# Score pass: order of the spread and transpose work on the tensor engine, and the semaphores that pace the one-hot buffers

A Trainium2 kernel in raw Bass, reviewed for correctness before it was run.

## The reference

~~~python
import numpy as np
import jax
import jax.numpy as jnp
def _softmax(x, axis=-1):
    return jax.nn.softmax(x, axis=axis)
def _gelu(x):
    return jax.nn.gelu(x, approximate=True)
def _silu(x):
    return jax.nn.silu(x)
def _sigmoid(x):
    return jax.nn.sigmoid(x)
def _layernorm(x, axis=-1, eps=1e-05):
    m = jnp.mean(x, axis=axis, keepdims=True)
    v = jnp.var(x, axis=axis, keepdims=True)
    return (x - m) / jnp.sqrt(v + eps)
def _scatter_add(tgt, idx, src, axis=0):
    return tgt.at[idx].add(src)
def _segment_sum(src, seg, n):
    return jax.ops.segment_sum(src, seg, n)
kernel_name = 'mk_gnn_preln_d4_gnn_r8_104db3'
def setup_inputs(seed: int=0):
    np.random.seed(seed)
    _w = jnp.asarray
    def _rec_inputs():
        import jax
        import jax.numpy as jnp
        _gk = jax.random.key(seed)
        x = -0.000202 + 1 * jax.random.normal(jax.random.fold_in(_gk, 1), (6250, 128), jnp.float32)
        _s = jax.random.randint(jax.random.fold_in(_gk, 2), (50000,), 0, 6250, jnp.int32)
        _d = jax.random.randint(jax.random.fold_in(_gk, 3), (50000,), 0, 6250, jnp.int32)
        _loop = jnp.arange(6250, dtype=jnp.int32)
        src = jnp.concatenate([_s, _d, _loop])
        dst = jnp.concatenate([_d, _s, _loop])
        _o = jnp.argsort(dst, stable=True)
        src = src[_o]
        dst = dst[_o]
        edge_weight = jax.random.uniform(jax.random.fold_in(_gk, 13), (106250,), jnp.float32, 0.0, 0.999999)
        return (x, src, dst, edge_weight)
    x, src, dst, edge_weight = _rec_inputs()
    def _L0_gnn_setup():
        import jax, jax.numpy as jnp
        import numpy as np
        N, IN, H, D = (6250, 128, 4, 32)
        HID = H * D
        E = 100000
        key = jax.random.key(seed)
        ks = jax.random.split(key, 16)
        s_in = 1.0 / np.sqrt(IN)
        s_g = 1.0 / np.sqrt(3 * HID)
        inp = {'feat': jax.random.normal(ks[0], (N, IN), jnp.float32), 'src': jax.random.randint(ks[1], (E,), 0, N, jnp.int32), 'dst': jax.random.randint(ks[2], (E,), 0, N, jnp.int32), 'Wq': jax.random.normal(ks[3], (IN, HID), jnp.float32) * s_in, 'bq': jnp.zeros((HID,), jnp.float32), 'Wk': jax.random.normal(ks[4], (IN, HID), jnp.float32) * s_in, 'bk': jnp.zeros((HID,), jnp.float32), 'Wv': jax.random.normal(ks[5], (IN, HID), jnp.float32) * s_in, 'bv': jnp.zeros((HID,), jnp.float32), 'Ws': jax.random.normal(ks[6], (IN, HID), jnp.float32) * s_in, 'bs': jnp.zeros((HID,), jnp.float32), 'Wg': jax.random.normal(ks[7], (3 * HID, 1), jnp.float32) * s_g, 'bg': jnp.zeros((1,), jnp.float32), 'gamma': jnp.ones((HID,), jnp.float32), 'beta': jnp.zeros((HID,), jnp.float32), 'alpha': jnp.asarray(0.25, jnp.float32)}
        return inp
    _L0_gnn_all = _L0_gnn_setup()
    _L0_gnn_in = {k: v for k, v in _L0_gnn_all.items() if k in ('Wq', 'bq', 'Wk', 'bk', 'Wv', 'bv', 'Ws', 'bs', 'Wg', 'bg', 'gamma', 'beta', 'alpha')}
    del _L0_gnn_all
    def _L1_gnn_setup():
        import jax, jax.numpy as jnp
        import numpy as np
        N_NODES = 6250
        N_EDGES = 100000
        IN_CH = 128
        OUT_CH = 128
        MLP_HID = 64
        key = jax.random.key(seed)
        ks = jax.random.split(key, 8)
        x = jax.random.normal(ks[0], (N_NODES, IN_CH), dtype=jnp.float32)
        edge_index = jax.random.randint(ks[1], (2, N_EDGES), 0, N_NODES, dtype=jnp.int64)
        s1 = 1.0 / np.sqrt(2 * IN_CH)
        mlp_w1 = jax.random.uniform(ks[2], (2 * IN_CH, MLP_HID), jnp.float32, -s1, s1)
        mlp_b1 = jax.random.uniform(ks[3], (MLP_HID,), jnp.float32, -s1, s1)
        s2 = 1.0 / np.sqrt(MLP_HID)
        mlp_w2 = jax.random.uniform(ks[4], (MLP_HID, 1), jnp.float32, -s2, s2)
        mlp_b2 = jax.random.uniform(ks[5], (1,), jnp.float32, -s2, s2)
        s3 = 1.0 / np.sqrt(IN_CH)
        conv_w = jax.random.uniform(ks[6], (IN_CH, OUT_CH), jnp.float32, -s3, s3)
        conv_b = jnp.zeros((OUT_CH,), jnp.float32)
        return {'x': x, 'edge_index': edge_index, 'mlp_w1': mlp_w1, 'mlp_b1': mlp_b1, 'mlp_w2': mlp_w2, 'mlp_b2': mlp_b2, 'conv_w': conv_w, 'conv_b': conv_b}
    _L1_gnn_all = _L1_gnn_setup()
    _L1_gnn_in = {k: v for k, v in _L1_gnn_all.items() if k in ('mlp_w1', 'mlp_b1', 'mlp_w2', 'mlp_b2', 'conv_w', 'conv_b')}
    del _L1_gnn_all
    def _L2_gnn_setup():
        import jax, jax.numpy as jnp
        import numpy as np
        N_NODES = 6250
        N_EDGES = 100000
        D = 128
        def gcn_conv(x, edge_index, W, b):
            n = x.shape[0]
            loop = jnp.arange(n)
            row = jnp.concatenate([edge_index[0], loop])
            col = jnp.concatenate([edge_index[1], loop])
            deg = jnp.zeros((n,), dtype=x.dtype).at[col].add(1.0)
            deg_inv_sqrt = jnp.where(deg > 0, jax.lax.rsqrt(deg), 0.0)
            norm = deg_inv_sqrt[row] * deg_inv_sqrt[col]
            h = x @ W
            msg = h[row] * norm[:, None]
            out = jax.ops.segment_sum(msg, col, num_segments=n)
            return out + b
        key = jax.random.key(seed)
        k1, k2, k3, k4 = jax.random.split(key, 4)
        x = jax.random.normal(k1, (N_NODES, D), dtype=jnp.float32)
        edge_index = jax.random.randint(k2, (2, N_EDGES), 0, N_NODES, dtype=jnp.int64)
        scale = 1.0 / np.sqrt(D)
        W1 = jax.random.normal(k3, (D, D), dtype=jnp.float32) * scale
        W2 = jax.random.normal(k4, (D, D), dtype=jnp.float32) * scale
        b1 = jnp.zeros((D,), dtype=jnp.float32)
        b2 = jnp.zeros((D,), dtype=jnp.float32)
        return {'x': x, 'edge_index': edge_index, 'W1': W1, 'b1': b1, 'W2': W2, 'b2': b2}
    _L2_gnn_all = _L2_gnn_setup()
    _L2_gnn_in = {k: v for k, v in _L2_gnn_all.items() if k in ('W1', 'b1', 'W2', 'b2')}
    del _L2_gnn_all
    def _L3_gnn_setup():
        import jax, jax.numpy as jnp
        import numpy as np
        N = 12500
        E = 200000
        IN_F = 128
        OUT_F = 32
        H = 4
        NEG_SLOPE = 0.2
        key = jax.random.key(seed)
        ks = jax.random.split(key, 7)
        x = jax.random.normal(ks[0], (N, IN_F), dtype=jnp.float32)
        edge_index = jax.random.randint(ks[1], (2, E), 0, N, dtype=jnp.int64)
        edge_weight = jax.random.uniform(ks[2], (E,), dtype=jnp.float32)
        gain = np.sqrt(2.0)
        w_bound = gain * np.sqrt(6.0 / (IN_F + OUT_F))
        a_bound = gain * np.sqrt(6.0 / (OUT_F + 1))
        W = jax.random.uniform(ks[3], (H, IN_F, OUT_F), dtype=jnp.float32, minval=-w_bound, maxval=w_bound)
        a_l = jax.random.uniform(ks[4], (H, OUT_F, 1), dtype=jnp.float32, minval=-a_bound, maxval=a_bound)
        a_r = jax.random.uniform(ks[5], (H, OUT_F, 1), dtype=jnp.float32, minval=-a_bound, maxval=a_bound)
        bias = jnp.zeros((H * OUT_F,), dtype=jnp.float32)
        return {'x': x, 'edge_index': edge_index, 'edge_weight': edge_weight, 'W': W, 'a_l': a_l, 'a_r': a_r, 'bias': bias}
    _L3_gnn_all = _L3_gnn_setup()
    _L3_gnn_in = {k: v for k, v in _L3_gnn_all.items() if k in ('W', 'a_l', 'a_r', 'bias')}
    del _L3_gnn_all
    return {'x': x, 'src': src, 'dst': dst, 'edge_weight': edge_weight, 'L0_gnn_Wq': _L0_gnn_in['Wq'], 'L0_gnn_bq': _L0_gnn_in['bq'], 'L0_gnn_Wk': _L0_gnn_in['Wk'], 'L0_gnn_bk': _L0_gnn_in['bk'], 'L0_gnn_Wv': _L0_gnn_in['Wv'], 'L0_gnn_bv': _L0_gnn_in['bv'], 'L0_gnn_Ws': _L0_gnn_in['Ws'], 'L0_gnn_bs': _L0_gnn_in['bs'], 'L0_gnn_Wg': _L0_gnn_in['Wg'], 'L0_gnn_bg': _L0_gnn_in['bg'], 'L0_gnn_gamma': _L0_gnn_in['gamma'], 'L0_gnn_beta': _L0_gnn_in['beta'], 'L0_gnn_alpha': _L0_gnn_in['alpha'], 'L1_gnn_mlp_w1': _L1_gnn_in['mlp_w1'], 'L1_gnn_mlp_b1': _L1_gnn_in['mlp_b1'], 'L1_gnn_mlp_w2': _L1_gnn_in['mlp_w2'], 'L1_gnn_mlp_b2': _L1_gnn_in['mlp_b2'], 'L1_gnn_conv_w': _L1_gnn_in['conv_w'], 'L1_gnn_conv_b': _L1_gnn_in['conv_b'], 'L2_gnn_W1': _L2_gnn_in['W1'], 'L2_gnn_b1': _L2_gnn_in['b1'], 'L2_gnn_W2': _L2_gnn_in['W2'], 'L2_gnn_b2': _L2_gnn_in['b2'], 'L3_gnn_W': _L3_gnn_in['W'], 'L3_gnn_a_l': _L3_gnn_in['a_l'], 'L3_gnn_a_r': _L3_gnn_in['a_r'], 'L3_gnn_bias': _L3_gnn_in['bias']}
def reference(x, src, dst, edge_weight, L0_gnn_Wq, L0_gnn_bq, L0_gnn_Wk, L0_gnn_bk, L0_gnn_Wv, L0_gnn_bv, L0_gnn_Ws, L0_gnn_bs, L0_gnn_Wg, L0_gnn_bg, L0_gnn_gamma, L0_gnn_beta, L0_gnn_alpha, L1_gnn_mlp_w1, L1_gnn_mlp_b1, L1_gnn_mlp_w2, L1_gnn_mlp_b2, L1_gnn_conv_w, L1_gnn_conv_b, L2_gnn_W1, L2_gnn_b1, L2_gnn_W2, L2_gnn_b2, L3_gnn_W, L3_gnn_a_l, L3_gnn_a_r, L3_gnn_bias):
    import jax
    import jax.numpy as jnp
    def _L0_gnn_ref(feat, src, dst, Wq, bq, Wk, bk, Wv, bv, Ws, bs, Wg, bg, gamma, beta, alpha):
        import jax, jax.numpy as jnp
        import numpy as np
        N, IN, H, D = (6250, 128, 4, 32)
        HID = H * D
        E = 100000
        n = feat.shape[0]
        q = (feat @ Wq + bq).reshape(n, H, D)
        k = (feat @ Wk + bk).reshape(n, H, D)
        v = (feat @ Wv + bv).reshape(n, H, D)
        a = jnp.einsum('ehd,ehd->eh', q[src], k[dst]) / jnp.sqrt(jnp.float32(D))
        m = jax.ops.segment_max(a, dst, num_segments=n)
        m = jax.lax.stop_gradient(jnp.where(jnp.isfinite(m), m, 0.0))
        ex = jnp.exp(a - m[dst])
        denom = jax.ops.segment_sum(ex, dst, num_segments=n)
        denom = jnp.where(denom > 0, denom, 1.0)
        sa = ex / denom[dst]
        msg = v[src] * sa[:, :, None]
        agg = jax.ops.segment_sum(msg, dst, num_segments=n).reshape(n, HID)
        skip = feat @ Ws + bs
        g = jax.nn.sigmoid(jnp.concatenate([skip, agg, skip - agg], axis=-1) @ Wg + bg)
        rst = g * skip + (1.0 - g) * agg
        mu = rst.mean(-1, keepdims=True)
        var = rst.var(-1, keepdims=True)
        rst = (rst - mu) * jax.lax.rsqrt(var + 1e-05) * gamma + beta
        rst = jnp.where(rst >= 0, rst, alpha * rst)
        return rst
    def _L1_gnn_ref(x, edge_index, mlp_w1, mlp_b1, mlp_w2, mlp_b2, conv_w, conv_b):
        import jax, jax.numpy as jnp
        import numpy as np
        N_NODES = 6250
        N_EDGES = 100000
        IN_CH = 128
        OUT_CH = 128
        MLP_HID = 64
        n = x.shape[0]
        row, col = (edge_index[0], edge_index[1])
        edge_feat = jnp.concatenate([x[row], x[col]], axis=-1)
        h = jax.nn.gelu(edge_feat @ mlp_w1 + mlp_b1, approximate=False)
        edge_weight = jax.nn.sigmoid(h @ mlp_w2 + mlp_b2)[:, 0]
        loop = jnp.arange(n, dtype=row.dtype)
        row_f = jnp.concatenate([row, loop])
        col_f = jnp.concatenate([col, loop])
        ew_f = jnp.concatenate([edge_weight, jnp.ones((n,), x.dtype)])
        deg = jax.ops.segment_sum(ew_f, col_f, num_segments=n)
        dinv = jnp.where(deg > 0, jax.lax.rsqrt(deg), 0.0)
        norm = dinv[row_f] * ew_f * dinv[col_f]
        xt = x @ conv_w
        msg = xt[row_f] * norm[:, None]
        out = jax.ops.segment_sum(msg, col_f, num_segments=n)
        return out + conv_b
    def _L2_gnn_ref(x, edge_index, W1, b1, W2, b2):
        import jax, jax.numpy as jnp
        import numpy as np
        N_NODES = 6250
        N_EDGES = 100000
        D = 128
        def gcn_conv(x, edge_index, W, b):
            n = x.shape[0]
            loop = jnp.arange(n)
            row = jnp.concatenate([edge_index[0], loop])
            col = jnp.concatenate([edge_index[1], loop])
            deg = jnp.zeros((n,), dtype=x.dtype).at[col].add(1.0)
            deg_inv_sqrt = jnp.where(deg > 0, jax.lax.rsqrt(deg), 0.0)
            norm = deg_inv_sqrt[row] * deg_inv_sqrt[col]
            h = x @ W
            msg = h[row] * norm[:, None]
            out = jax.ops.segment_sum(msg, col, num_segments=n)
            return out + b
        h = gcn_conv(x, edge_index, W1, b1)
        h = gcn_conv(h, edge_index, W2, b2)
        return jax.nn.leaky_relu(h, negative_slope=0.1)
    def _L3_gnn_ref(x, edge_index, edge_weight, W, a_l, a_r, bias):
        import jax, jax.numpy as jnp
        import numpy as np
        N = 12500
        E = 200000
        IN_F = 128
        OUT_F = 32
        H = 4
        NEG_SLOPE = 0.2
        n = x.shape[0]
        row, col = (edge_index[0], edge_index[1])
        Wh = jnp.einsum('ni,hio->hno', x, W)
        e_l = jnp.einsum('hno,ho->hn', Wh, a_l[..., 0])
        e_r = jnp.einsum('hno,ho->hn', Wh, a_r[..., 0])
        e = e_l[:, row] + e_r[:, col]
        e = jax.nn.leaky_relu(e, negative_slope=NEG_SLOPE)
        e = e + jnp.log(jnp.clip(edge_weight, 1e-08, None))[None, :]
        eT = e.T
        e_max = jax.ops.segment_max(eT, col, num_segments=n)
        alpha = jnp.exp(eT - e_max[col])
        alpha_sum = jax.ops.segment_sum(alpha, col, num_segments=n)
        alpha = alpha / (alpha_sum[col] + 1e-08)
        msgs = alpha[:, :, None] * jnp.transpose(Wh, (1, 0, 2))[row]
        out = jax.ops.segment_sum(msgs, col, num_segments=n)
        out = out.reshape(n, -1) + bias
        return out
    edge_index = jnp.stack([src, dst])
    h = jnp.maximum(_layernorm(x, axis=-1), 0.0)
    x = x + _L0_gnn_ref(h, src, dst, L0_gnn_Wq, L0_gnn_bq, L0_gnn_Wk, L0_gnn_bk, L0_gnn_Wv, L0_gnn_bv, L0_gnn_Ws, L0_gnn_bs, L0_gnn_Wg, L0_gnn_bg, L0_gnn_gamma, L0_gnn_beta, L0_gnn_alpha)
    h = jnp.maximum(_layernorm(x, axis=-1), 0.0)
    x = x + _L1_gnn_ref(h, edge_index, L1_gnn_mlp_w1, L1_gnn_mlp_b1, L1_gnn_mlp_w2, L1_gnn_mlp_b2, L1_gnn_conv_w, L1_gnn_conv_b)
    h = jnp.maximum(_layernorm(x, axis=-1), 0.0)
    x = x + _L2_gnn_ref(h, edge_index, L2_gnn_W1, L2_gnn_b1, L2_gnn_W2, L2_gnn_b2)
    h = jnp.maximum(_layernorm(x, axis=-1), 0.0)
    x = x + _L3_gnn_ref(h, edge_index, edge_weight, L3_gnn_W, L3_gnn_a_l, L3_gnn_a_r, L3_gnn_bias)
    return x
_drawn_inputs = setup_inputs
def setup_inputs(seed=0):
    import zlib
    import numpy as np
    out = dict(_drawn_inputs(seed))
    spreads = {'L0_gnn_bq': (0.0, 2.0),
     'L0_gnn_bk': (0.0, 0.8),
     'L0_gnn_bv': (0.0, 0.1),
     'L0_gnn_bs': (0.0, 0.1),
     'L0_gnn_gamma': (1.0, 0.2),
     'L0_gnn_beta': (0.0, 0.1),
     'L1_gnn_conv_b': (0.0, 0.1),
     'L2_gnn_b1': (0.0, 0.1),
     'L2_gnn_b2': (0.0, 0.1),
     'L3_gnn_bias': (0.0, 0.1)}
    factors = {'L1_gnn_mlp_w1': 8.0, 'L1_gnn_mlp_b1': 26.837, 'L1_gnn_mlp_w2': 8.0}
    for name, (base, spread) in spreads.items():
        noise = np.random.default_rng([zlib.crc32(name.encode()), seed]).standard_normal(out[name].shape)
        drawn = base * np.exp(spread * noise) if base else spread * noise
        out[name] = jnp.asarray(drawn.astype(out[name].dtype))
    for name, factor in factors.items():
        out[name] = (out[name] * factor).astype(out[name].dtype)
    return out
~~~

## The kernel before

This version passed the check below.

Parts that the change does not touch are left out, as marked.

~~~python
import concourse.bass as bass
from concourse import mybir
from contextlib import ExitStack
fp32 = mybir.dt.float32
i32 = mybir.dt.int32
ALU = mybir.AluOpType
ACT = mybir.ActivationFunctionType
AX = mybir.AxisListType.X
P = 128
N = 6250
E = 106250
F = 128
H = 4
D = F // H
NB = -(-N // P)
NTAIL = N - (NB - 1) * P
NPAD = NB * P
TB = 8
T = -(-E // (P * 32)) * 32
EP = T * P
BATCHES = T // TB
ROUNDS = BATCHES // 2
ROWS = NPAD + P
GB = 7
GROUPS = NB // GB
CH = 32
CT = T // CH
CE = CT * P
BIG = 1e30
SCALE = 1.0 / float(D) ** 0.5
# ... lines 31 to 47 left out
def gnn_kernel(nc, a, out):
    ctx = ExitStack()
    def sb(name, shape, dt=fp32, where=None):
        return (where or ctx).enter_context(nc.sbuf_tensor(name, shape, dt))
    def ps(where, name, shape):
        return where.enter_context(nc.psum_tensor(name, shape, fp32))
    def sem(where, name):
        s = nc.alloc_semaphore(name)
        where.sems.append(s)
        return s
    def dram(name, shape):
        return nc.dram_tensor(name, shape, fp32, kind="Internal").ap()
# ... lines 60 to 67 left out
    with ctx:
# ... lines 69 to 108 left out
            with nc.Block() as block:
                @block.sync
                def _(sp):
                    sp.dma_start(dst_pt[:], a["dst_pt"]).then_inc(s_in, 16)
                    sp.dma_start(base_all[:], bass.AP(tensor=a["dst_pt"].tensor, offset=0, ap=[[0, P], [1, T]])
                                 ).then_inc(s_in, 16)
                    sp.dma_start(src_idx[:], a["src_pt"]).then_inc(s_in, 16)
                    sp.wait_ge(s_zero, 1)
                    sp.dma_start(x_nat[:, 0:NB - 1, :], a["x"][0:(NB - 1) * P, :].rearrange("(b p) f -> p b f", p=P)
                                 ).then_inc(s_in, 16)
                    sp.dma_start(x_nat[0:NTAIL, NB - 1, :], a["x"][(NB - 1) * P:N, :]).then_inc(s_in, 16)
                    loads = [(w_of["in"][:, k * F:(k + 1) * F], a["L0_gnn_W" + c]) for k, c in enumerate("qvks")]
                    loads += [(b_in[:, k * F:(k + 1) * F], bcast(a["L0_gnn_b" + c], F)) for k, c in enumerate("qvks")]
                    loads += [(w_of["gate"][:, 0:F // 2], a["L1_gnn_mlp_w1"][0:F, :]),
                              (w_of["gate"][:, F // 2:F], a["L1_gnn_mlp_w1"][F:2 * F, :]),
                              (w_of["gate"][:, F:2 * F], a["L1_gnn_conv_w"]),
                              (b_gate[:, F // 2:F], bcast(a["L1_gnn_mlp_b1"], F // 2)),
                              (wg[:].rearrange("p k f -> p (k f)"), bcast(a["L0_gnn_Wg"], 3 * F)),
                              (col[:, 0:1], bcast(a["L1_gnn_mlp_b2"], 1)), (col[:, 1:2], bcast(a["L0_gnn_bg"], 1)),
                              (col[:, 2:3], bcast(a["L0_gnn_alpha"], 1)),
                              (row_of["mlp"][:, 0:F // 2], bcast(a["L1_gnn_mlp_w2"], F // 2)),
                              (row_of["gamma"][:], bcast(a["L0_gnn_gamma"], F)),
                              (row_of["beta"][:], bcast(a["L0_gnn_beta"], F)),
                              (w_of["gcn"][:], a["L2_gnn_W1"]), (row_of["gcn"][:], bcast(a["L1_gnn_conv_b"], F)),
                              (w_of["mid"][:], a["L2_gnn_W2"]), (row_of["mid"][:], bcast(a["L2_gnn_b1"], F)),
                              (row_of["gat"][:], bcast(a["L2_gnn_b2"], F)),
                              (row_of["out"][:], bcast(a["L3_gnn_bias"], F))]
                    loads += [(w_of["gat"][:, h * D:(h + 1) * D], a["L3_gnn_W"][h]) for h in range(H)]
                    sp.wait_ge(s_zero, 1)
                    for to, of in loads:
                        sp.dma_start(to, of).then_inc(s_ld, 16)
                    for k, name in enumerate(("L3_gnn_a_l", "L3_gnn_a_r")):
                        for h in range(H):
                            sp.dma_start(att[h * D:(h + 1) * D, k * H + h:k * H + h + 1], a[name][h]).then_inc(s_att, 16)
                    tabs = (tab_qv, tab_k, tab_a, tab_b, tab_row, tab_wh, tab_er)
                    for t in tabs:
                        sp.dma_start(t[NPAD:ROWS, :], zero[:, 0:t.shape[1]]).then_inc(s_pad, 16)
                    sp.wait_ge(s_ld, 16 * len(loads))
                    sp.wait_ge(s_att, 16 * 2 * H)
                    sp.wait_ge(s_pad, 16 * len(tabs))
                    sp.wait_ge(s_in, 16 * 5)
                @block.gpsimd
                def _(pool):
                    nc.gpsimd.iota(iota[:], [[1, P]], base=0, channel_multiplier=0,
                                   allow_small_or_imprecise_dtypes=True).then_inc(s_io, 1)
                    nc.gpsimd.memset(ident[:], 0.0).then_inc(s_io, 1)
                    pool.wait_ge(s_io, 2)
                    nc.gpsimd.affine_select(out=ident[:], in_=ident[:], compare_op=ALU.not_equal, fill=1.0,
                                            base=0, pattern=[[-1, P]], channel_multiplier=1).then_inc(s_io, 1)
                @block.vector
                def _(dve):
                    nc.vector.memset(x_nat[:, NB - 1, :], 0.0)
                    nc.vector.memset(att[:], 0.0)
                    nc.vector.memset(b_gate[:], 0.0)
                    nc.vector.memset(zero[:], 0.0).then_inc(s_zero, 1)
                    nc.vector.memset(local[:], 0.0)
                    nc.vector.memset(base[:], 0)
                    nc.vector.memset(ones[:], 1.0).then_inc(s_set, 1)
                    dve.wait_ge(s_in, 16 * 5)
                    dve.wait_ge(s_set, 1)
                    nc.vector.tensor_tensor(local[:, 0:T], dst_pt[:], base_all[:], ALU.subtract)
                    nc.vector.tensor_copy(base[0:1, 0:T], dst_pt[0:1, :])
                    dve.wait_ge(s_ld, 16 * 29)
                    nc.vector.tensor_tensor(wgs[:, 0, :], wg[:, 0, :], wg[:, 2, :], ALU.add)
                    nc.vector.tensor_tensor(wgs[:, 1, :], wg[:, 1, :], wg[:, 2, :], ALU.subtract)
                    dve.wait_ge(s_gatT, 1)
                    nc.vector.tensor_copy(gatT[:], pW[:, 0, :]).then_inc(s_gatc, 1)
                    dve.wait_ge(s_wa, 1)
                    nc.vector.tensor_copy(w_of["gat"][:, F:F + 2 * H], pW[:, 1, 0:2 * H])
                @block.tensor
                def _(pe):
                    pe.wait_ge(s_ld, 16 * 29)
                    pe.wait_ge(s_io, 3)
                    nc.tensor.transpose(pW[:, 0, :], w_of["gat"][:, 0:F], ident[:]).then_inc(s_gatT, 1)
                    pe.wait_ge(s_gatc, 1)
                    pe.wait_ge(s_att, 16 * 2 * H)
                    nc.tensor.matmul(pW[:, 1, 0:2 * H], gatT[:], att[:], start=True, stop=True).then_inc(s_wa, 1)
        def onehot(dst, n):
            return nc.vector.tensor_tensor(dst, iota[:].unsqueeze(1).to_broadcast([P, TB, P]),
                                           local[:, bass.ds(n * TB, TB)].unsqueeze(2).to_broadcast([P, TB, P]),
                                           ALU.is_equal)
        def score_pass(layer):
            table, win = {0: (tab_qv, tab_k), 1: (tab_a, tab_b), 3: (tab_wh, tab_er)}[layer]
            RW, WW = table.shape[1], win.shape[1]
            spills = layer != 1
            v0 = F if layer == 0 else 0
            with Phase(nc) as cx:
                L = f"l{layer}_"
                idx = sb(L + "idx", [P, 2 * TB], i32, cx)
                rows = sb(L + "rows", [P, 2 * TB, RW], fp32, cx)
                hot = sb(L + "hot", [P, 2, TB, P], fp32, cx)
                hotT = sb(L + "hotT", [P, 2, TB, P], fp32, cx)
                winr = sb(L + "winr", [P, 2 * TB, WW], fp32, cx)
                pT = ps(cx, L + "pT", [P, TB, P])
                pK = ps(cx, L + "pK", [P, 2, TB, WW])
                s_rows = [sem(cx, L + f"s_rows{b}") for b in range(2)]
                s_win = [sem(cx, L + f"s_win{b}") for b in range(2)]
                s_spill = [sem(cx, L + f"s_spill{b}") for b in range(2)]
                s_idx = sem(cx, L + "s_idx")
                s_used = sem(cx, L + "s_used")
                s_hot = sem(cx, L + "s_hot")
                s_tr = sem(cx, L + "s_tr")
                s_hotT = sem(cx, L + "s_hotT")
                s_dst = sem(cx, L + "s_dst")
                s_chain = sem(cx, L + "s_chain")
                s_ew = sem(cx, L + "s_ew")
                if layer == 1:
                    pre = sb(L + "pre", [P, 2, TB, WW], fp32, cx)
                    act = sb(L + "act", [P, 2, TB, WW], fp32, cx)
                    logit = sb(L + "logit", [P, 2, TB], fp32, cx)
                    lo = sb(L + "lo", [P, 2, TB, P], fp32, cx)
                    hi = sb(L + "hi", [P, 2, TB, 2 * NB], fp32, cx)
                    dst_i = sb(L + "dst_i", [P, T], i32, cx)
                    dst_d = sb(L + "dst_d", [P, T], i32, cx)
                    dlo, dhi = acc[:, 0, 0:T], acc[:, 1, 0:T]
                    zer = sb(L + "zer", [P, P], fp32, cx)
                    pD = ps(cx, L + "pD", [P, 2 * NB])
                    s_dl = sem(cx, L + "s_dl")
                    s_pre = s_used
                    s_act = sem(cx, L + "s_act")
                    s_logit = sem(cx, L + "s_logit")
                    s_edge = sem(cx, L + "s_edge")
                    s_hi = sem(cx, L + "s_hi")
                    s_count = sem(cx, L + "s_count")
                    s_deg = sem(cx, L + "s_deg")
                    s_dend = sem(cx, L + "s_dend")
                    s_sqrt = sem(cx, L + "s_sqrt")
                    s_zer = sem(cx, L + "s_zer")
                if layer == 0:
                    prod = sb(L + "prod", [P, 2, TB, F], fp32, cx)
                if layer == 3:
                    lin = sb(L + "lin", [P, 2, TB, H], fp32, cx)
                    lnw = sb(L + "lnw", [P, T], fp32, cx)
                    s_lin = sem(cx, L + "s_lin")
                    s_lnc = sem(cx, L + "s_lnc")
                    s_lnw = sem(cx, L + "s_lnw")
                with nc.Block() as block:
                    @block.sync
                    def _(sp):
                        if layer == 1:
                            sp.dma_start(dst_i[:], a["dst_pt"]).then_inc(s_dl, 16)
                            sp.sem_inc(s_deg, 2)
                        if layer == 3:
                            sp.dma_start(lnw[:], a["ew_pt"]).then_inc(s_ew, 16)
                        sp.sem_inc(s_dst, 2)
                        for b in range(2):
                            sp.sem_inc(s_spill[b], 16)
                        regs = [sp.alloc_register(L + f"win{u}") for u in range(TB)]
                        def load_windows(n, b):
                            sp.load(regs, base[0:1, bass.ds(n * TB, TB)])
                            sp.wait_ge(s_dst, n + 1)
                            for u in range(TB):
                                at = sp.snap(regs[u], min_val=0, max_val=N)
                                sp.dma_start(winr[:, b * TB + u, :], win[bass.ds(at, P), :]).then_inc(s_win[b], 16)
                        def store_values(n, b, i):
                            sp.wait_ge(s_rows[b], i * (16 * TB) + 16 * TB)
                            sp.dma_start(spill[:, bass.ds(n * TB, TB), :], rows[:, b * TB:(b + 1) * TB, v0:v0 + F]
                                         ).then_inc(s_spill[b], 16)
                        load_windows(0, 0)
                        with sp.Fori(0, ROUNDS) as i:
                            for b in range(2):
                                load_windows(i * 2 + b + 1, 1 - b)
                                if spills:
                                    store_values(i * 2 + b, b, i)
                        if spills:
                            for b in range(2):
                                sp.wait_ge(s_spill[b], 16 * (ROUNDS + 1))
                        sp.wait_ge(s_win[0], 16 * TB * (ROUNDS + 1))
                    @block.gpsimd
                    def _(pool):
                        pool.sem_inc(s_used, 2)
                        with pool.Fori(0, ROUNDS) as i:
                            for b in range(2):
                                pool.wait_ge(s_used, i * 2 + b + 1)
                                if spills:
                                    pool.wait_ge(s_spill[b], i * 16 + 16)
                                nc.gpsimd.tensor_copy(idx[:, b * TB:(b + 1) * TB],
                                                      src_idx[:, bass.ds((i * 2 + b) * TB, TB)]).then_inc(s_idx, 1)
                                pool.wait_ge(s_idx, 1)
                                pool.wait_ge(s_idx, i * 2 + b + 1)
                                for u in range(b * TB, (b + 1) * TB):
                                    nc.gpsimd.indirect_dma_start(
                                        rows[:, u, :], None, table,
                                        bass.IndirectOffsetOnAxis(idx[:, u:u + 1], 0)).then_inc(s_rows[b], 16)
                    @block.tensor
                    def _(pe):
                        def turn(n, b):
                            pe.wait_ge(s_hot, n + 1)
                            for u in range(TB):
                                last = nc.tensor.transpose(pT[:, u, :], hot[:, b, u, :], ident[:])
                            last.then_inc(s_tr, 1)
                        if layer == 1:
                            pe.wait_ge(s_zer, 1)
                            nc.tensor.matmul(pD[:], zer[:], zer[:, 0:2 * NB], start=True, stop=False)
                        def spread(n, b, i):
                            pe.wait_ge(s_win[b], i * (16 * TB) + 16 * TB)
                            pe.wait_ge(s_used, n + 1)
                            for u in range(TB):
                                last = nc.tensor.matmul(pK[:, b, u, :], hotT[:, b, u, :], winr[:, b * TB + u, :],
                                                        start=True, stop=True)
                            last.then_inc(s_dst, 1)
                        def degrees(n, b):
                            pe.wait_ge(s_hi, n + 1)
                            for u in range(TB):
                                last = nc.tensor.matmul(pD[:], lo[:, b, u, :], hi[:, b, u, :], start=False, stop=False)
                            last.then_inc(s_deg, 1)
                        def step(n, b, i):
                            pe.wait_ge(s_hotT, n + 1)
                            turn(n + 1, 1 - b)
                            spread(n, b, i)
                        turn(0, 0)
                        step(0, 0, 0)
                        with pe.Fori(0, ROUNDS - 1) as i:
                            step(i * 2 + 1, 1, i)
                            if layer == 1:
                                degrees(i * 2, 0)
                            step(i * 2 + 2, 0, i + 1)
                            if layer == 1:
                                degrees(i * 2 + 1, 1)
                        step(BATCHES - 1, 1, ROUNDS - 1)
                        if layer == 1:
                            degrees(BATCHES - 2, 0)
                            degrees(BATCHES - 1, 1)
                            nc.tensor.matmul(pD[:], zer[:], zer[:, 0:2 * NB], start=False, stop=True
                                             ).then_inc(s_dend, 1)
                    @block.scalar
                    def _(act_e):
                        def copy_turned(n, b):
                            act_e.wait_ge(s_tr, n + 1)
                            act_e.wait_ge(s_dst, n + 1)
                            nc.scalar.activation(hotT[:, b, 0:4, :], pT[:, 0:4, :], ACT.Copy)
                            nc.scalar.activation(hotT[:, b, 4:8, :], pT[:, 4:8, :], ACT.Copy).then_inc(s_hotT, 1)
                        if layer == 3:
                            act_e.wait_ge(s_lnc, 1)
                            nc.scalar.activation(lnw[:], lnw[:], ACT.Ln).then_inc(s_lnw, 1)
                        copy_turned(0, 0)
                        with act_e.Fori(0, ROUNDS) as i:
                            for b in range(2):
                                n = i * 2 + b
                                copy_turned(n + 1, 1 - b)
                                if layer == 1:
                                    act_e.wait_ge(s_pre, n + 3)
                                    nc.scalar.activation(act[:, b], pre[:, b], ACT.Gelu).then_inc(s_act, 1)
                                    act_e.wait_ge(s_logit, n + 1)
                                    nc.scalar.activation(score[:, bass.ds(n * TB, TB)], logit[:, b], ACT.Sigmoid,
                                                         bias=col[:, 0:1]).then_inc(s_edge, 1)
                        if layer == 1:
                            act_e.wait_ge(s_dend, 2)
                            nc.scalar.activation(dinv[:], dinv[:], ACT.Sqrt).then_inc(s_sqrt, 1)
                    @block.vector
                    def _(dve):
                        if layer == 1:
                            nc.vector.memset(zer[:], 0.0).then_inc(s_zer, 1)
                            dve.wait_ge(s_dl, 16)
                            pc = Chain(dve, s_ew)
                            pc.link(nc.vector.tensor_scalar(dst_d[:], dst_i[:], P - 1, None, ALU.bitwise_and))
                            pc.link(nc.vector.tensor_copy(dlo, dst_d[:]))
                            pc.link(nc.vector.tensor_scalar(dst_d[:], dst_i[:], 7, None, ALU.logical_shift_right))
                            pc.link(nc.vector.tensor_copy(dhi, dst_d[:]))
                        if layer == 3:
                            dve.wait_ge(s_ew, 16)
                            nc.vector.tensor_scalar(lnw[:], lnw[:], 1e-8, None, ALU.max).then_inc(s_lnc, 1)
                            dve.wait_ge(s_lnw, 1)
                        onehot(hot[:, 0], 0).then_inc(s_hot, 1)
                        def meet(n, b, i):
                            rb = rows[:, b * TB:(b + 1) * TB, :]
                            dve.wait_ge(s_dst, n + 2)
                            onehot(hot[:, 1 - b], n + 1).then_inc(s_hot, 1)
                            dve.wait_ge(s_dst, n + 3)
                            dve.wait_ge(s_rows[b], i * (16 * TB) + 16 * TB)
                            if layer == 0:
                                for g in range(2):
                                    nc.vector.tensor_tensor(prod[:, b, 4 * g:4 * g + 4, :], rb[:, 4 * g:4 * g + 4, 0:F],
                                                            pK[:, b, 4 * g:4 * g + 4, :], ALU.mult).then_inc(s_chain, 1)
                                dve.wait_ge(s_chain, 2)
                                dve.wait_ge(s_chain, n * 2 + 2)
                                nc.vector.tensor_reduce(
                                    of_batch(n), prod[:, b].rearrange("p t (h d) -> p t h d", d=D), AX, ALU.add
                                ).then_inc(s_used, 1)
                            if layer == 1:
                                nc.vector.tensor_tensor(pre[:, b], rb, pK[:, b], ALU.add).then_inc(s_pre, 1)
                            if layer == 3:
                                nc.vector.tensor_tensor(lin[:, b], rb[:, :, F:F + H], pK[:, b], ALU.add
                                                        ).then_inc(s_chain, 1)
                                dve.wait_ge(s_chain, n * 2 + 1)
                                nc.vector.scalar_tensor_tensor(lin[:, b], lin[:, b], 0.2, lin[:, b],
                                                               ALU.mult, ALU.max).then_inc(s_chain, 1)
                                dve.wait_ge(s_chain, n * 2 + 2)
                                nc.vector.tensor_tensor(
                                    of_batch(n), lin[:, b],
                                    lnw[:, bass.ds(n * TB, TB)].unsqueeze(2).to_broadcast([P, TB, H]), ALU.add
                                ).then_inc(s_used, 1)
                        def mlp_out(n, b):
                            dve.wait_ge(s_act, n + 1)
                            nc.vector.tensor_tensor(act[:, b], act[:, b],
                                                    row_of["mlp"][:, 0:WW].unsqueeze(1).to_broadcast([P, TB, WW]), ALU.mult
                                                    ).then_inc(s_chain, 1)
                            dve.wait_ge(s_chain, n + 1)
                            nc.vector.tensor_reduce(logit[:, b], act[:, b], AX, ALU.add).then_inc(s_logit, 1)
                        def degree_operands(n, b):
                            dve.wait_ge(s_deg, n + 1)
                            nc.vector.tensor_tensor(
                                lo[:, b], iota[:].unsqueeze(1).to_broadcast([P, TB, P]),
                                dlo[:, bass.ds(n * TB, TB)].unsqueeze(2).to_broadcast([P, TB, P]), ALU.is_equal)
                            nc.vector.tensor_tensor(
                                hi[:, b, :, NB:2 * NB], iota[:, 0:NB].unsqueeze(1).to_broadcast([P, TB, NB]),
                                dhi[:, bass.ds(n * TB, TB)].unsqueeze(2).to_broadcast([P, TB, NB]),
                                ALU.is_equal).then_inc(s_count, 1)
                            dve.wait_ge(s_edge, n + 1)
                            dve.wait_ge(s_count, n + 1)
                            nc.vector.tensor_tensor(
                                hi[:, b, :, 0:NB], hi[:, b, :, NB:2 * NB],
                                score[:, bass.ds(n * TB, TB)].unsqueeze(2).to_broadcast([P, TB, NB]),
                                ALU.mult).then_inc(s_hi, 1)
                        if layer == 1:
                            meet(0, 0, 0)
                            mlp_out(0, 0)
                            with dve.Fori(0, ROUNDS - 1) as i:
                                meet(i * 2 + 1, 1, i)
                                degree_operands(i * 2, 0)
                                mlp_out(i * 2 + 1, 1)
                                meet(i * 2 + 2, 0, i + 1)
                                degree_operands(i * 2 + 1, 1)
                                mlp_out(i * 2 + 2, 0)
                            meet(BATCHES - 1, 1, ROUNDS - 1)
                            degree_operands(BATCHES - 2, 0)
                            mlp_out(BATCHES - 1, 1)
                            degree_operands(BATCHES - 1, 1)
                        else:
                            with dve.Fori(0, ROUNDS) as i:
                                for b in range(2):
                                    meet(i * 2 + b, b, i)
                        if layer == 1:
                            dve.wait_ge(s_dend, 1)
                            nc.vector.tensor_scalar(dinv[:], pD[:], 1.0, None, ALU.add).then_inc(s_dend, 1)
                            dve.wait_ge(s_sqrt, 1)
                            nc.vector.reciprocal(dinv[:], dinv[:])
        def softmax(layer):
            scale, eps = (SCALE, 0.0) if layer == 0 else (1.0, 1e-8)
            with Phase(nc) as cx:
                L = f"x{layer}_"
                dchunk = sb(L + "dchunk", [P, CE + 2], i32, cx)
                room = acc[:].rearrange("p k n -> p (k n)")
                same = room[:, 0:CE + 1]
                brk = room[:, CE + 1:2 * CE + 2]
                lg = sb(L + "lg", [P, CE], fp32, cx)
                fw = room[:, 2 * CE + 2:3 * CE + 2]
                bw = sb(L + "bw", [P, CE], fp32, cx)
                whole = sb(L + "whole", [P, 2], fp32, cx)
                rowg = sb(L + "rowg", [1, 2, P], fp32, cx)
                rowp = sb(L + "rowp", [1, 2, P], fp32, cx)
                carry = sb(L + "carry", [1, 4, P + 1], fp32, cx)
                init = sb(L + "init", [P, 4], fp32, cx)
                pB = ps(cx, L + "pB", [P, CT, P])
                pR = ps(cx, L + "pR", [P, 4 * P])
                s_dc = sem(cx, L + "s_dc")
                s_turn = sem(cx, L + "s_turn")
                s_lg = sem(cx, L + "s_lg")
                s_whole = sem(cx, L + "s_whole")
                s_rowg = sem(cx, L + "s_rowg")
                s_end = sem(cx, L + "s_end")
                s_row = sem(cx, L + "s_row")
                s_car = sem(cx, L + "s_car")
                s_init = sem(cx, L + "s_init")
                s_c = sem(cx, L + "s_c")
                s_exp = sem(cx, L + "s_exp")
                s_diff = sem(cx, L + "s_diff")
                s_w = sem(cx, L + "s_w")
                s_back = sem(cx, L + "s_back")
                by_chunk = score[:].rearrange("p (q j) -> p j q", j=CT)
                ends = [(fw, CE - 1), (bw, 0), (fw, CE - 1), (bw, 0)]
                with nc.Block() as block:
                    @block.sync
                    def _(sp):
                        for h in range(H):
                            sp.dma_start(dchunk[h * CH:(h + 1) * CH, :],
                                         bass.AP(tensor=a["dst_line"].tensor, offset=0, ap=[[CE, CH], [1, CE + 2]])
                                         ).then_inc(s_dc, 16)
                        sp.wait_ge(s_dc, 16 * H)
                    @block.tensor
                    def _(pe):
                        for j in range(CT):
                            last = nc.tensor.transpose(pB[:, j, :], by_chunk[:, j], ident[:])
                        last.then_inc(s_turn, 1)
                        pe.wait_ge(s_whole, 1)
                        for k in range(2):
                            last = nc.tensor.matmul(pR[0:1, k * P:(k + 1) * P], whole[:, k:k + 1], ident[:],
                                                    start=True, stop=True)
                        last.then_inc(s_rowg, 1)
                        for k, (buf, at) in enumerate(ends):
                            pe.wait_ge(s_end, k + 1)
                            nc.tensor.matmul(pR[0:1, 2 * P:3 * P], buf[:, at:at + 1], ident[:], start=True, stop=True
                                             ).then_inc(s_row, 1)
                            pe.wait_ge(s_car, k + 1)
                            o = k % 2
                            nc.tensor.matmul(pR[:, 3 * P:3 * P + 1], carry[0:1, k, o:o + P], ones[:],
                                             start=True, stop=True).then_inc(s_init, 1)
                        pe.wait_ge(s_w, 1)
                        for j in range(CT):
                            last = nc.tensor.transpose(pB[:, j, :], lg[:, j * P:(j + 1) * P], ident[:])
                        last.then_inc(s_back, 1)
                    @block.scalar
                    def _(act_e):
                        act_e.wait_ge(s_turn, 1)
                        for j in range(0, CT, 4):
                            m = min(4, CT - j)
                            last = nc.scalar.activation(lg[:, j * P:(j + m) * P].rearrange("p (j e) -> p j e", e=P),
                                                        pB[:, j:j + m, :], ACT.Copy)
                        last.then_inc(s_lg, 1)
                        act_e.wait_ge(s_diff, 1)
                        nc.scalar.activation(lg[:], lg[:], ACT.Exp, scale=scale).then_inc(s_exp, 1)
                        act_e.wait_ge(s_back, 1)
                        for j in range(0, CT, 4):
                            m = min(4, CT - j)
# ... lines 523 to 562 left out
        def aggregate(name, weights, gather):
            with Phase(nc) as cx:
                L = name + "_"
# ... lines 566 to 586 left out
                with nc.Block() as block:
                    @block.gpsimd
                    def _(pool):
                        pool.sem_inc(s_wrow, 2)
                        if not gather:
                            with pool.Fori(0, ROUNDS) as i:
# ... lines 593 to 633 left out
                    def _(dve):
# ... lines 635 to 641 left out
                        def add_windows(n, b):
                            dve.load(regs, base[0:1, bass.ds(n * TB, TB)])
                            dve.wait_ge(s_sum, n + 3)
                            for u in range(TB):
                                at = dve.snap(regs[u], min_val=0, max_val=N)
                                dve.wait_ge(s_add, n * TB + u + 1)
                                nc.vector.tensor_tensor(acc[:, u % 2, bass.ds(at, P)], acc[:, u % 2, bass.ds(at, P)],
                                                        pA[:, b, u, :], ALU.add).then_inc(s_add, 1)
                        dve.sem_inc(s_sum, 2)
                        nc.vector.memset(acc[:], 0.0).then_inc(s_add, 2)
                        prepare(0, 0, 0)
# ... lines 653 to 660 left out
        def node_phase(kind):
# ... lines 662 to 666 left out
            SW = {"in": 3 * F, "gate": F, "gat": F + 2 * H}.get(kind, 1)
            RING = 4
            with Phase(nc) as cx:
                L = kind + "_"
# ... lines 671 to 720 left out
                with nc.Block() as block:
                    @block.sync
                    def _(sp):
                        sp.sem_inc(s_st[0], 16)
                        sp.sem_inc(s_st[1], 16)
                        sp.sem_inc(s_ht, 2)
                        sp.sem_inc(s_hT, 1)
                        sp.sem_inc(s_mm, GB)
                        sp.sem_inc(s_sums, 1)
                        sp.sem_inc(s_read, 1)
                        sp.sem_inc(s_ev, RING)
                        def store(g, b, i):
                            if kind == "out":
# ... lines 734 to 837 left out
                    def _(dve):
# ... lines 839 to 856 left out
                        def first(g, b):
# ... lines 858 to 885 left out
                            if kind in ("gcn", "mid", "gat"):
# ... lines 887 to 894 left out
                                if kind == "mid":
                                    dve.wait_ge(s_read, g + 2)
                                    dve.sem_inc(s_h, 1)
                                    return
                                dve.wait_ge(s_read, g + 2)
                                if kind == "gat":
                                    c.link(nc.vector.scalar_tensor_tensor(tmp[:], tmp[:], 0.1, tmp[:], ALU.mult, ALU.max))
                            if kind == "out":
                                nc.vector.tensor_tensor(xi, agg, over_blocks(row_of["out"][:]), ALU.add).then_inc(s_x, 1)
                                dve.wait_ge(s_x, g + 1)
                                dve.sem_inc(s_read, 1)
                                return
                            if kind != "in":
# ... lines 908 to 968 left out
_WEIGHTS = ['L0_gnn_Wq', 'L0_gnn_bq', 'L0_gnn_Wk', 'L0_gnn_bk', 'L0_gnn_Wv', 'L0_gnn_bv', 'L0_gnn_Ws', 'L0_gnn_bs',
# ... lines 970 to 972 left out
def kernel(**inputs):
# ... lines 974 to 991 left out
    args = {n: nc.dram_tensor("in_" + n, v.shape, _mybir.dt.from_np(v.dtype), kind="ExternalInput").ap()
            for n, v in arrays.items()}
    out = nc.dram_tensor("out_0", (N, F), _mybir.dt.float32, kind="ExternalOutput").ap()
# ... lines 995 to 998 left out
~~~

## The change

In each score pass the tensor engine now issues `spread(n)` as soon as `hotT` of batch n is ready, and transposes the next batch's one-hot afterwards. The window product therefore no longer waits for the next one-hot to be built. The vector engine frees a `hot` half by waiting for the transposes that read it (`s_tr`) instead of a later product (`s_dst`). `s_tr` starts at one so that the first trip needs no special case, and the scalar engine's wait on it moves up by one.

~~~diff
--- before.py
+++ after.py
@@ -250,8 +250,9 @@
                             sp.sem_inc(s_deg, 2)
                         if layer == 3:
                             sp.dma_start(lnw[:], a["ew_pt"]).then_inc(s_ew, 16)
                         sp.sem_inc(s_dst, 2)
+                        sp.sem_inc(s_tr, 1)
                         for b in range(2):
                             sp.sem_inc(s_spill[b], 16)
                         regs = [sp.alloc_register(L + f"win{u}") for u in range(TB)]
                         def load_windows(n, b):
@@ -313,10 +314,10 @@
                                 last = nc.tensor.matmul(pD[:], lo[:, b, u, :], hi[:, b, u, :], start=False, stop=False)
                             last.then_inc(s_deg, 1)
                         def step(n, b, i):
                             pe.wait_ge(s_hotT, n + 1)
+                            spread(n, b, i)
                             turn(n + 1, 1 - b)
-                            spread(n, b, i)
                         turn(0, 0)
                         step(0, 0, 0)
                         with pe.Fori(0, ROUNDS - 1) as i:
                             step(i * 2 + 1, 1, i)
@@ -333,9 +334,9 @@
                                              ).then_inc(s_dend, 1)
                     @block.scalar
                     def _(act_e):
                         def copy_turned(n, b):
-                            act_e.wait_ge(s_tr, n + 1)
+                            act_e.wait_ge(s_tr, n + 2)
                             act_e.wait_ge(s_dst, n + 1)
                             nc.scalar.activation(hotT[:, b, 0:4, :], pT[:, 0:4, :], ACT.Copy)
                             nc.scalar.activation(hotT[:, b, 4:8, :], pT[:, 4:8, :], ACT.Copy).then_inc(s_hotT, 1)
                         if layer == 3:
@@ -371,9 +372,9 @@
                             dve.wait_ge(s_lnw, 1)
                         onehot(hot[:, 0], 0).then_inc(s_hot, 1)
                         def meet(n, b, i):
                             rb = rows[:, b * TB:(b + 1) * TB, :]
-                            dve.wait_ge(s_dst, n + 2)
+                            dve.wait_ge(s_tr, n + 1)
                             onehot(hot[:, 1 - b], n + 1).then_inc(s_hot, 1)
                             dve.wait_ge(s_dst, n + 3)
                             dve.wait_ge(s_rows[b], i * (16 * TB) + 16 * TB)
                             if layer == 0:
~~~

## The check

The check is the build for the chip, then a run in the instruction-level simulator with its race detector on. The run must end, and the outputs must be finite and agree with the reference within bounds. The ways it can end:

A. it passes
B. a data race: two accesses to the same memory (SBUF, PSUM or DRAM) that nothing orders, a PSUM bank conflict among them
C. a semaphore race: a wait that different increments can meet, or an increment or clear that is not ordered with a wait and can change what the wait sees
D. deadlock or hang: instructions wait on each other for ever, whether the build finds the cycle, the simulator stops, or the run times out
E. NaN or inf turns up in an output or on the way
F. wrong values: finite, but they differ from the reference by more than the check allows
G. a read of memory that was never written or still holds another tile's data, or an access out of bounds
H. the build refuses the kernel: no space, an operand or instruction that the hardware rules do not allow, or a check of the builder such as low-precision accumulation
I. the chip stops the program with an error

## The review, before the run

**Counts.** `s_tr` is now 1 (SP) plus one per `turn`. `copy_turned(n)` waits for n+2, so `turn(0..n)` are done. `meet(n)` waits for n+1, so `turn(n-1)`, the last reader of `hot[:, 1-b]`, is done before `onehot(hot[:, 1-b], n + 1)`. Turns, copies and one-hots each run 0..BATCHES. The numbers agree.

**Deadlock.** `spread(n)` needs `s_hotT` n+1, its windows, and `s_used` n+1 (`meet(n-2)`). `turn(n+1)` needs `s_hot` n+2, which `meet(n)` gives before it waits for `s_dst` n+3. `load_windows(n+1)` needs `s_dst` n+2, which is `spread(n-1)`. There is no cycle.

**pT and hotT.** `turn(n+1)` still follows `pe.wait_ge(s_hotT, n + 1)`, so ACT has read `pT`. `copy_turned(n)` waits for `s_dst` n+1, which is `spread(n-2)`, so that `hotT` half is free. Both are safe.

**Same half of pK.** `spread(n)` rewrites the half that `meet(n-2)` read, and `s_used` n+1 covers that. Safe.

**The preload of `s_tr`.** Three other preloads visible in this pass are credits that the first producer waits for, directly or through another engine:
- `s_dst`: `spread(0)` follows `copy_turned(0)`, which waits for `s_dst` 1.
- `s_used`: the first DVE increment follows `spread(0)`, which waits for `s_used` 1.
- `s_deg`: the first `degrees` follows `degree_operands`, which waits for `s_deg` 1.

`s_tr` breaks that pattern. `turn(0)` waits only for `s_hot` 1, which comes from `onehot(hot[:, 0], 0)`. Neither depends on `sp.sem_inc(s_tr, 1)`.

SP's increment and PE's first increment are therefore unordered. In `meet(0)`, `dve.wait_ge(s_tr, n + 1)` is a wait for 1, and either increment can meet it.

From value 2 on there is no ambiguity. `copy_turned(0)` needs both increments, and `turn(1)` comes after that copy. The data at trip 0 are harmless too, because `hot[:, 1]` has no earlier reader in the phase. It is still a wait with two possible causes, and it first occurs in layer 0. In layers 1 and 3 the DVE waits for a DMA that SP issued before the `sem_inc`, which does not order the `sem_inc` either.

Overshoot on `s_dst` is different. Its increments form a chain: SP's, then PE's in program order.

**PSUM banks.** Before the change `spread(n+1)` came after `turn(n+2)`, hence after `onehot(n+2)`, which the DVE issues after `meet(n)` has read `pK`. That ordering is gone: in layers 0 and 3 `spread(n+1)` needs only `s_used` n+2, which is `meet(n-1)`. It can write `pK[:, 1-b]` while `meet(n)` reads `pK[:, b]`.
- Layer 0: one half is 8·128·4 = 4 KiB, two banks of its own. Safe.
- Layer 1: one half is 8·64·4 = 2 KiB, one bank of its own. Safe.
- Layer 3: WW = H = 4, so `pK` is 2·8·4·4 = 256 bytes and both halves share one bank.

The Trainium skill's page "PSUM — Partial Sum Buffer" says to guard by bank and quadrant rather than by address. In layer 3 a PE write and a DVE read of one bank are now unordered. This is a real second fault, but it lies three layers after the first.

**Other checks.** `winr` halves are reloaded only after `s_dst` n+1. `rows` is still guarded by `s_used` and `s_spill`. In layer 1 ACT's `s_pre` n+3 matches two preloads plus n+1. `degrees` and `s_hi` keep their order after both steps. Shapes, dtypes, arithmetic and allocation do not change, so NaN, wrong values, unwritten reads and a build refusal have little support.

**Least trusted place.** It is `sp.sem_inc(s_tr, 1)` against the first `turn(0)`, with layer 3's shared `pK` bank next. Preloading on PE before `turn(0)` would order the two increments. Padding `pK` to one bank per half would cure the other.

A 0.12, B 0.32, C 0.50, D 0.02, E 0.01, F 0.01, G 0.01, H 0.01, I 0.00

Forecast: C

## The result

The version failed with a semaphore race.

~~~text
SemaphoreRace: PE (I-1270) increments semaphore 109:l0_s_tr from 1 to 2 and is not ordered after DVE (I-10752)'s wait for it >= 1, which can be met by SP (I-945) (incremented it to 1) and also by this update: on hardware the wait may pass after either.
~~~

## The repair

A later version passed the same check. Against the failing version:

~~~diff
--- before.py
+++ after.py
@@ -194,19 +194,19 @@
             v0 = F if layer == 0 else 0
             with Phase(nc) as cx:
                 L = f"l{layer}_"
                 idx = sb(L + "idx", [P, 2 * TB], i32, cx)
                 rows = sb(L + "rows", [P, 2 * TB, RW], fp32, cx)
                 hot = sb(L + "hot", [P, 2, TB, P], fp32, cx)
                 hotT = sb(L + "hotT", [P, 2, TB, P], fp32, cx)
                 winr = sb(L + "winr", [P, 2 * TB, WW], fp32, cx)
                 pT = ps(cx, L + "pT", [P, TB, P])
-                pK = ps(cx, L + "pK", [P, 2, TB, WW])
+                pK = ps(cx, L + "pK", [P, 2, TB, max(WW, F // 2)])[:, :, :, 0:WW]
                 s_rows = [sem(cx, L + f"s_rows{b}") for b in range(2)]
                 s_win = [sem(cx, L + f"s_win{b}") for b in range(2)]
                 s_spill = [sem(cx, L + f"s_spill{b}") for b in range(2)]
                 s_idx = sem(cx, L + "s_idx")
                 s_used = sem(cx, L + "s_used")
                 s_hot = sem(cx, L + "s_hot")
                 s_tr = sem(cx, L + "s_tr")
                 s_hotT = sem(cx, L + "s_hotT")
                 s_dst = sem(cx, L + "s_dst")
@@ -245,19 +245,18 @@
                 with nc.Block() as block:
                     @block.sync
                     def _(sp):
                         if layer == 1:
                             sp.dma_start(dst_i[:], a["dst_pt"]).then_inc(s_dl, 16)
                             sp.sem_inc(s_deg, 2)
                         if layer == 3:
                             sp.dma_start(lnw[:], a["ew_pt"]).then_inc(s_ew, 16)
                         sp.sem_inc(s_dst, 2)
-                        sp.sem_inc(s_tr, 1)
                         for b in range(2):
                             sp.sem_inc(s_spill[b], 16)
                         regs = [sp.alloc_register(L + f"win{u}") for u in range(TB)]
                         def load_windows(n, b):
                             sp.load(regs, base[0:1, bass.ds(n * TB, TB)])
                             sp.wait_ge(s_dst, n + 1)
                             for u in range(TB):
                                 at = sp.snap(regs[u], min_val=0, max_val=N)
                                 sp.dma_start(winr[:, b * TB + u, :], win[bass.ds(at, P), :]).then_inc(s_win[b], 16)
@@ -364,18 +363,19 @@
                             pc = Chain(dve, s_ew)
                             pc.link(nc.vector.tensor_scalar(dst_d[:], dst_i[:], P - 1, None, ALU.bitwise_and))
                             pc.link(nc.vector.tensor_copy(dlo, dst_d[:]))
                             pc.link(nc.vector.tensor_scalar(dst_d[:], dst_i[:], 7, None, ALU.logical_shift_right))
                             pc.link(nc.vector.tensor_copy(dhi, dst_d[:]))
                         if layer == 3:
                             dve.wait_ge(s_ew, 16)
                             nc.vector.tensor_scalar(lnw[:], lnw[:], 1e-8, None, ALU.max).then_inc(s_lnc, 1)
                             dve.wait_ge(s_lnw, 1)
+                        dve.sem_inc(s_tr, 1)
                         onehot(hot[:, 0], 0).then_inc(s_hot, 1)
                         def meet(n, b, i):
                             rb = rows[:, b * TB:(b + 1) * TB, :]
                             dve.wait_ge(s_tr, n + 1)
                             onehot(hot[:, 1 - b], n + 1).then_inc(s_hot, 1)
                             dve.wait_ge(s_dst, n + 3)
                             dve.wait_ge(s_rows[b], i * (16 * TB) + 16 * TB)
                             if layer == 0:
                                 for g in range(2):
~~~

## Which parts matter

Each of these was run through the same check:

- only the part of the repair at lines 203 to 203 (from `pK = ps(cx, L + "pK", [P, 2, TB, WW])`) of the failing version: failed with a semaphore race, as before
- only the part of the repair at lines 254 to 254 (from `sp.sem_inc(s_tr, 1)`) of the failing version: deadlocked ("DeadlockException: Deadlock detected! / simulate(): machine quiescent with 5 timeline(s) still parked — deadlock: /   core 0 I-10731: parked on SemWait { wait: SyncWait { sync_type: semaphore, id: 111, ant_name: Some("l0_s_dst"), wait_mode: sem_ge_reg, wait_value: None, wait_reg: Some("SP_tmp_1099") }, receive_overhead_ns: 0 }")
- only the part of the repair at lines 373 to 373 (from `onehot(hot[:, 0], 0).then_inc(s_hot, 1)`) of the failing version: read memory that it had not written, or went out of bounds ("RuntimeError: Attempt to read data for psum tensor l0_pT (id: 5) accessed memory that's potentially conflicting with /   - pW (line 53, ")
- the repair without its part at lines 203 to 203 (from `pK = ps(cx, L + "pK", [P, 2, TB, WW])`) of the failing version: failed with a data race ("PsumBankConflict: PSUM bank conflict (core 0): PE WRITE(l3_pK) and the earlier DVE READ(l3_pK) both use PSUM bank 2, partitions 0-31, and nothing orders them: the earlier instruction is DVE instruction #6331 and engine PE is only synchronized with DVE instructions through #6330. Two engines may not access one 2048-byte PSUM bank within the same 32-partition quadrant at the same time, reads included and whether or not their bytes overlap (here partitions 0-127 on DVE and 0-127 on PE): the bank is one single-ported RAM per partition and the hardware does n")
- the repair without its part at lines 254 to 254 (from `sp.sem_inc(s_tr, 1)`) of the failing version: read memory that it had not written, or went out of bounds ("RuntimeError: Attempt to read data for psum tensor l0_pT (id: 5) accessed memory that's potentially conflicting with /   - pW (line 53, ")
- the repair without its part at lines 373 to 373 (from `onehot(hot[:, 0], 0).then_inc(s_hot, 1)`) of the failing version: deadlocked ("DeadlockException: Deadlock detected! / simulate(): machine quiescent with 5 timeline(s) still parked — deadlock: /   core 0 I-10731: parked on SemWait { wait: SyncWait { sync_type: semaphore, id: 111, ant_name: Some("l0_s_dst"), wait_mode: sem_ge_reg, wait_value: None, wait_reg: Some("SP_tmp_1099") }, receive_overhead_ns: 0 }")

## Why

**The fault.** The cause is the new preload `sp.sem_inc(s_tr, 1)` together with the new wait `dve.wait_ge(s_tr, n + 1)` in `meet`. Before the change only PE incremented `s_tr`, through `turn`. After it, SP and PE both do.

PE's first increment comes from `turn(0, 0)`. That turn waits only for `s_hot` 1, which `onehot(hot[:, 0], 0)` gives on DVE. Nothing on that path waits for SP's `sem_inc`, so the two increments are unordered.

In `meet(0, 0, i)` the wait is for 1. SP's increment from 0 to 1 can meet it. If SP is late, PE's increment meets it. `turn(0)` also does not wait for DVE to pass that wait.

This is what the tool reports. PE takes `l0_s_tr` from 1 to 2, is "not ordered after" DVE's wait for 1, and that wait "can be met by SP" and "also by this update".

From 2 upward the value has one meaning. `copy_turned(0)` waits for 2, which needs both increments, and `turn(1)` waits for that copy through `s_hotT`.

**The repair of this fault.** It moves the preload: `sp.sem_inc(s_tr, 1)` goes, and `dve.sem_inc(s_tr, 1)` appears before `onehot(hot[:, 0], 0).then_inc(s_hot, 1)`. DVE's own increment now stands before its wait for 1, so that wait is already met whatever PE does. PE's first increment also comes after it, through `s_hot`. The double cause is removed, not hidden.

The two lines work only as a pair:
- **Deletion alone deadlocks.** On PE, `turn(0, 0)` comes first and raises `s_tr` to 1. `step(0, 0, 0)` then waits for `s_hotT` 1, and `turn(1)` stands behind that wait. On ACT, `copy_turned(0, 0)` waits for `s_tr` 2 before the copies that raise `s_hotT`. ACT needs `turn(1)`, and PE needs ACT's copy. The printed timeline, parked on `l0_s_dst`, is downstream: `spread(0)` never runs.
- **Addition alone makes the preload 2.** `copy_turned(0)` can then pass before `turn(0)` and read `pT` unwritten. The run stops on a read of `l0_pT`.

**The second fault.** The padding of `pK` has nothing to do with the reported race; alone it fails as before. It cures another fault of the same change. With `spread` ahead of `turn`, `spread(n+1)` no longer waits for `onehot(n+2)`, which DVE issues after `meet(n)` has read `pK`. PE may therefore write one half while DVE reads the other.

In layer 3 both halves take 2·8·4·4 = 256 bytes, inside one bank. `max(WW, F // 2)` makes each half 8·64·4 = 2048 bytes, one bank. Layer 0 is wider already, and layer 1 already has 64 columns. Without this line the repair fails with `PsumBankConflict` on `l3_pK`.

**Not settled.** The first run stops in layer 0, so it does not show whether the `s_tr` race is also reported in layers 1 and 3. A preload on PE before `turn(0, 0)` was not run.

## On a chip

By the code shown, the reported race would do no harm: whichever increment meets the wait for 1, it only releases `onehot(hot[:, 1 - b], n + 1)` into a half that no earlier trip of the pass has read, and every later value needs both increments. The `l3_pK` conflict behind it would do harm whenever the PE write and the DVE read fell at the same time, since the Trainium skill's page "PSUM — Partial Sum Buffer" says that such a collision raises an error and mostly returns wrong data to the reader.

## The review in hindsight

The review was right in letter and cause. The deciding step was to compare the new preload with the existing ones and ask whether the first producer waits for it: "`turn(0)` waits only for `s_hot` 1", and "Neither depends on `sp.sem_inc(s_tr, 1)`". It then noted that the wait for 1 in `meet(0)` can be met by either engine, first in layer 0, which is what the tool printed.

It set chained overshoot on `s_dst` apart from this case. The repaired version, which keeps that overshoot, passed.

It also worked out the shared `pK` bank of layer 3 in bytes, and the run without the `pK` line confirmed it. Its ranking of the two, with layer 0 coming before layer 3, held.

Its suggested preload on PE differs from the repair's preload on DVE and was not run. Its padding of `pK` to one bank per half is what the repair does.

## What to carry to other kernels

When a semaphore gets a starting credit from one engine and its increments from another, check that the first real increment is ordered after the credit. If it is not, and the waiting engine is not ordered after the credit either, a wait for the first value has two possible causes; giving the credit on the waiting engine, ahead of the instruction that releases the producer, removed that here. Move such a credit as one change: here dropping it deadlocked, and doubling it let a reader run ahead of its writer. When producer work is moved earlier, recheck double buffers in PSUM by bank, since small shapes can put both halves in one.
